# Expert phase software-pipelined: the output finishing and scatter of each unit deferred into the following unit's trip

A Trainium2 kernel in raw Bass, reviewed for correctness before it was run.

## The reference

~~~python
import numpy as np
import jax
import jax.numpy as jnp
def _softmax(x, axis=-1):
    return jax.nn.softmax(x, axis=axis)
def _gelu(x):
    return jax.nn.gelu(x, approximate=True)
def _silu(x):
    return jax.nn.silu(x)
def _sigmoid(x):
    return jax.nn.sigmoid(x)
def _layernorm(x, axis=-1, eps=1e-05):
    m = jnp.mean(x, axis=axis, keepdims=True)
    v = jnp.var(x, axis=axis, keepdims=True)
    return (x - m) / jnp.sqrt(v + eps)
def _scatter_add(tgt, idx, src, axis=0):
    return tgt.at[idx].add(src)
def _segment_sum(src, seg, n):
    return jax.ops.segment_sum(src, seg, n)
kernel_name = 'mk_gnn_ffn_d1_gnn_r64_27c195'
def setup_inputs(seed: int=0):
    np.random.seed(seed)
    _w = jnp.asarray
    def _rec_inputs():
        import jax
        import jax.numpy as jnp
        _gk = jax.random.key(seed)
        x = -0.0003713 + 1 * jax.random.normal(jax.random.fold_in(_gk, 1), (50000, 256), jnp.float32)
        src = jax.random.randint(jax.random.fold_in(_gk, 2), (25000,), 0, 50000, jnp.int32)
        dst = jax.random.randint(jax.random.fold_in(_gk, 3), (25000,), 0, 50000, jnp.int32)
        _o = jnp.argsort(dst, stable=True)
        src = src[_o]
        dst = dst[_o]
        edge_weight = 0.00107675 + 0.999702 * jax.random.normal(jax.random.fold_in(_gk, 12), (25000,), jnp.float32)
        return (x, src, dst, edge_weight)
    x, src, dst, edge_weight = _rec_inputs()
    def _L0_gnn_setup():
        import jax, jax.numpy as jnp
        import numpy as np
        N = 50000
        NNZ = 12500
        D = 256
        key = jax.random.key(seed)
        k1, k2, k3, k4 = jax.random.split(key, 4)
        m = jax.random.normal(k1, (N, D), dtype=jnp.float32)
        row = jnp.sort(jax.random.randint(k2, (NNZ,), 0, N))
        col = jax.random.randint(k3, (NNZ,), 0, N)
        vals = jax.random.normal(k4, (NNZ,), dtype=jnp.float32)
        return {'m': m, 'row': row, 'col': col, 'vals': vals}
    _L0_gnn_all = _L0_gnn_setup()
    _L0_gnn_in = {k: v for k, v in _L0_gnn_all.items() if k in ()}
    del _L0_gnn_all
    def _L0_ffn_setup():
        import math
        import jax, jax.numpy as jnp
        import numpy as np
        CAPACITY_FACTOR = 1.25
        key = jax.random.key(seed)
        ks = jax.random.split(key, 5)
        B, L, D, F, E = (8, 128, 256, 1024, 8)
        h = jax.random.normal(ks[0], (B, L, D), dtype=jnp.float32)
        gate_w = jax.random.normal(ks[1], (D, E), dtype=jnp.float32) * 0.02
        gate_b = jnp.zeros((E,), dtype=jnp.float32)
        w1 = jax.random.normal(ks[2], (E, D, F), dtype=jnp.float32) * (1.0 / math.sqrt(D))
        b1 = jnp.zeros((E, F), dtype=jnp.float32)
        w2 = jax.random.normal(ks[3], (E, F, D), dtype=jnp.float32) * (1.0 / math.sqrt(F))
        b2 = jnp.zeros((E, D), dtype=jnp.float32)
        return {'h': h, 'gate_w': gate_w, 'gate_b': gate_b, 'w1': w1, 'b1': b1, 'w2': w2, 'b2': b2}
    _L0_ffn_all = _L0_ffn_setup()
    _L0_ffn_in = {k: v for k, v in _L0_ffn_all.items() if k in ('gate_w', 'gate_b', 'w1', 'b1', 'w2', 'b2')}
    del _L0_ffn_all
    return {'x': x, 'src': src, 'dst': dst, 'edge_weight': edge_weight, 'L0_ffn_gate_w': _L0_ffn_in['gate_w'], 'L0_ffn_gate_b': _L0_ffn_in['gate_b'], 'L0_ffn_w1': _L0_ffn_in['w1'], 'L0_ffn_b1': _L0_ffn_in['b1'], 'L0_ffn_w2': _L0_ffn_in['w2'], 'L0_ffn_b2': _L0_ffn_in['b2']}
def reference(x, src, dst, edge_weight, L0_ffn_gate_w, L0_ffn_gate_b, L0_ffn_w1, L0_ffn_b1, L0_ffn_w2, L0_ffn_b2):
    import jax
    import jax.numpy as jnp
    def _L0_gnn_ref(m, row, col, vals):
        import jax, jax.numpy as jnp
        import numpy as np
        N = 50000
        NNZ = 12500
        D = 256
        H = m.astype(jnp.float16)
        v = vals.astype(jnp.float16)
        msgs = H[col] * v[:, None]
        out = jax.ops.segment_sum(msgs, row, num_segments=N)
        return out.astype(m.dtype)
    def _L0_ffn_ref(h, gate_w, gate_b, w1, b1, w2, b2):
        import math
        import jax, jax.numpy as jnp
        import numpy as np
        CAPACITY_FACTOR = 1.25
        B, L, D = h.shape
        E = gate_w.shape[1]
        T = B * L
        C = max(1, math.ceil(CAPACITY_FACTOR * T / E))
        x = h.reshape(T, D)
        logits = x @ gate_w + gate_b
        probs = jax.nn.softmax(logits, axis=-1)
        idx = jnp.argmax(probs, axis=-1)
        prb = jnp.take_along_axis(probs, idx[:, None], axis=1)[:, 0]
        one_hot = jax.nn.one_hot(idx, E, dtype=jnp.float32)
        pos = (jnp.cumsum(one_hot, axis=0) * one_hot).sum(-1).astype(jnp.int32) - 1
        kept = pos < C
        pos_safe = jnp.where(kept, pos, C)
        buf = jnp.zeros((E, C, D), dtype=h.dtype).at[idx, pos_safe].set(x, mode='drop')
        hmid = jax.nn.relu(jnp.einsum('ecd,edf->ecf', buf, w1) + b1[:, None, :])
        ybuf = jnp.einsum('ecf,efd->ecd', hmid, w2) + b2[:, None, :]
        pos_g = jnp.minimum(pos, C - 1)
        y_tok = ybuf[idx, pos_g] * (prb * kept)[:, None]
        y = y_tok.reshape(B, L, D)
        y = jnp.nan_to_num(y, nan=0.0, posinf=10000.0, neginf=-10000.0)
        return y
    x = x + _L0_gnn_ref(_layernorm(x, axis=-1), src, dst, edge_weight)
    x = x + _L0_ffn_ref(_layernorm(x, axis=-1)[None], L0_ffn_gate_w, L0_ffn_gate_b, L0_ffn_w1, L0_ffn_b1, L0_ffn_w2, L0_ffn_b2)[0]
    return x
_drawn_inputs = setup_inputs
def setup_inputs(seed=0):
    import zlib
    import numpy as np
    out = dict(_drawn_inputs(seed))
    spreads = {'L0_ffn_gate_b': (0.0, 0.1), 'L0_ffn_b1': (0.0, 0.742), 'L0_ffn_b2': (0.0, 0.524)}
    factors = {}
    for name, (base, spread) in spreads.items():
        noise = np.random.default_rng([zlib.crc32(name.encode()), seed]).standard_normal(out[name].shape)
        drawn = base * np.exp(spread * noise) if base else spread * noise
        out[name] = jnp.asarray(drawn.astype(out[name].dtype))
    for name, factor in factors.items():
        out[name] = (out[name] * factor).astype(out[name].dtype)
    return out
~~~

## The kernel before

This version passed the check below.

Parts that the change does not touch are left out, as marked.

~~~python
import math
from contextlib import ExitStack
import concourse.bass as bass
from concourse import mybir
ALU = mybir.AluOpType
ACT = mybir.ActivationFunctionType
AX = mybir.AxisListType
F32 = mybir.dt.float32
F32R = mybir.dt.float32r
F16 = mybir.dt.float16
I32 = mybir.dt.int32
U8 = mybir.dt.uint8
P = 128
G = 8
STEP = G * P
EPS = 1e-5
CAPACITY_FACTOR = 1.25
FLAG = float(1 << 20)
MEAN, RSTD, TOKEN, LOGIT = 0, 1, 2, 3
RING = 8
AGGS = 4
class Count:
# ... lines 23 to 29 left out
HOLD = 8
INPUTS = 4
# ... lines 32 to 39 left out
def edge_and_constants(nc, ctx, t):
    x, src, dst, weight = t["x"], t["src"], t["dst"], t["weight"]
    agg = t["agg"]
    N, D = x.shape
    M = src.shape[0]
    S = -(-M // STEP)
    LAST = S - 1
    REPEATED = S * STEP - M
# ... lines 48 to 50 left out
    def sb(name, shape, dt):
        return ctx.enter_context(nc.sbuf_tensor(name, shape, dt))
    def sem(name):
        return ctx.enter_context(nc.semaphore(name))
# ... lines 55 to 78 left out
    ps_sum = ctx.enter_context(nc.psum_tensor("ps_sum", [P, G, D], F32))
    ps_cnt = ctx.enter_context(nc.psum_tensor("ps_cnt", [P, 512], F32))
# ... lines 81 to 99 left out
    BANKS = G * D // 512
    PER_BANK = G // BANKS
# ... lines 102 to 104 left out
    ZEROS = agg_v.shape[0]
    assert S // HOLD >= 2
    with nc.Block() as block:
        @block.sync
        def _(sp):
# ... lines 110 to 114 left out
            def load(i, r):
                s, h = HOLD * i + r, r % INPUTS
                b = base_of(i, r)
                sp.dma_start(dst_col[:, r, :], row_view(dst[bass.ds(b, STEP)])).then_inc(dst_loaded[r], 16)
                if not (isinstance(i, int) and s < INPUTS):
                    sp.wait_ge(edge_done, s + 1 - INPUTS)
                sp.dma_start(src_col[:, h, :], row_view(src[bass.ds(b, STEP)])).then_inc(idx_loaded[h], 16)
                sp.dma_start(w_col[:, h, :], row_view(weight[bass.ds(b, STEP)])).then_inc(idx_loaded[h], 16)
                sp.dma_start(src_row[:, h, :], src[bass.ds(b, STEP)].partition_broadcast(P))\
                    .then_inc(idx_loaded[h], 16)
# ... lines 125 to 132 left out
            WF = raw.shape[1] // 2
# ... lines 134 to 139 left out
        def _(pool):
# ... lines 141 to 175 left out
            HEAD = HOLD * G
            SPREAD = S * G - HEAD
# ... lines 178 to 188 left out
        def _(act):
            act.wait_ge(set_up, 2)
            def normalise(i, r):
                s, h, q = HOLD * i + r, r % 2, r % INPUTS
                act.wait_ge(stats_ready, s + 1)
# ... lines 194 to 216 left out
        def _(v):
# ... lines 218 to 223 left out
            SET, PER = 1, 6
# ... lines 225 to 229 left out
            def body(i, r):
# ... lines 231 to 258 left out
                v.scalar_tensor_tensor(out=offset[:, h, :], in0=mv[:, h, :, 0], scalar=-1.0, in1=rstd[:, h, :],
                                       op0=ALU.mult, op1=ALU.mult).then_inc(scale_ready, 1)
                masks(h, q, range(G // 2 + 1, G)).then_inc(step, n.inc())
                v.wait_ge(step, n.now())
# ... lines 263 to 272 left out
                v.scalar_tensor_tensor(out=shift[:], in0=ps_cnt[:, 0:G], scalar=0.5, in1=shift[:],
                                       op0=ALU.is_gt, op1=ALU.mult).then_inc(step, n.inc())
                v.wait_ge(step, n.now())
                if not (isinstance(i, int) and i == 0):
                    v.wait_ge(added[r], 16 * G * i)
                v.tensor_tensor(target[:, r, :], shift[:], srcf[:, h, :], ALU.add).then_inc(edge_done, 1)
                assert n.n == PER, n.n
            steps(v, S, HOLD, body)
# ... lines 281 to 304 left out
def route_tokens(nc, ctx, t):
    x, agg, slots, out = t["x"], t["agg"], t["slots"], t["out"]
    gate_w, gate_b = t["gate_w"], t["gate_b"]
    N, D = x.shape
    E = gate_w.shape[1]
    KD = D // P
    W = slots.shape[1]
    C, QUEUE, UNIT, UMAX = t["C"], t["QUEUE"], t["UNIT"], t["UMAX"]
    S = -(-N // STEP)
    LAST = S - 1
    REPEATED = S * STEP - N
# ... lines 316 to 323 left out
    def sb(name, shape, dt):
        return ctx.enter_context(nc.sbuf_tensor(name, shape, dt))
    def sem(name):
        return ctx.enter_context(nc.semaphore(name))
# ... lines 328 to 335 left out
    BLANK = blank.shape[1] * P
# ... lines 337 to 362 left out
    ps_A = ctx.enter_context(nc.psum_tensor("ps_A", [P, G, D], F32))
    ps_T = ctx.enter_context(nc.psum_tensor("ps_T", [P, 2, 4, P], F32))
    ps_L = ctx.enter_context(nc.psum_tensor("ps_L", [P, 512], F32))
    ps_R = ctx.enter_context(nc.psum_tensor("ps_R", [P, 512], F32))
# ... lines 367 to 411 left out
    BANKS = G * KD * P // 512
    PER_BANK = G * KD // BANKS
    LEAD = 3
    with nc.Block() as block:
# ... lines 416 to 459 left out
        def _(pool):
            pool.iota(token_i[:], [[1, G]], base=0, channel_multiplier=G).then_inc(pool_set, 1)
            pool.iota(expert_i[:], [[1, E]], base=0, channel_multiplier=0).then_inc(pool_set, 1)
            pool.iota(bound_i[:], [[0, E], [UNIT, UMAX]], base=0, channel_multiplier=0).then_inc(pool_set, 1)
            pool.memset(fresh[:], 1.0).then_inc(pool_set, 1)
            pool.memset(upto[:], 1.0).then_inc(pool_set, 1)
# ... lines 466 to 471 left out
            PIECE = 512
            parts = [slice(c, c + PIECE) for c in range(0, raw.shape[1], PIECE)]
            for part in parts:
                last = pool.tensor_copy(whi[:, 0, part], raw[:, part])
            last.then_inc(split, 1)
            pool.wait_ge(split, 1)
            for part in parts:
                last = pool.tensor_tensor(wlo[:, 0, part], raw[:, part], whi[:, 0, part].bitcast(F32), ALU.subtract)
            last.then_inc(split, 1)
            def body(i, r):
                s = RING * i + r
# ... lines 483 to 494 left out
        def _(act):
# ... lines 496 to 513 left out
            def body(i, r):
# ... lines 515 to 520 left out
                act.nop(nofuse=True)
                def normalise(k):
                    for g in range(k * G // BANKS, (k + 1) * G // BANKS):
                        last = act.activation(h[:, q, g, :], x1[:, r, g, :], ACT.Identity,
# ... lines 525 to 629 left out
        def _(v):
# ... lines 631 to 637 left out
            v.wait_ge(step, 1)
            v.tensor_scalar(prefer[:], expert[:], -1.0, float(E), ALU.mult, ALU.add).then_inc(step, 1)
            v.wait_ge(step, 2)
            v.tensor_copy(token[:, 0, :], token_i[:]).then_inc(vector_set, 1)
            v.memset(blank[:], 0.0).then_inc(blank_set, 1)
            v.wait_ge(blank_set, 1)
            v.memset(blank[:, :, TOKEN:TOKEN + 1].bitcast(I32), 1 << 20).then_inc(blank_set, 1)
            v.wait_ge(b1_turned, 1)
            v.tensor_copy(b1c[:], ps_L[:, 0:B1]).then_inc(b1_ready, 1)
            SET = 2
            def add(i, r):
                s = RING * i + r
                v.wait_ge(agg_up, s + 1)
                v.wait_ge(x_loaded[r], 16 * (i + 1))
                v.tensor_tensor(x1[:, r], ps_A[:], x1[:, r], ALU.add).then_inc(x1_ready, 1)
            def statistics(i, r):
                s = RING * i + r
# ... lines 655 to 665 left out
            def scales(i, r):
# ... lines 667 to 673 left out
                v.scalar_tensor_tensor(out=shift[:, q, :], in0=rec[:, r, :, MEAN], scalar=-1.0,
                                       in1=rec[:, r, :, RSTD], op0=ALU.mult, op1=ALU.mult).then_inc(norm_ready, 1)
            def choice(i, r):
                s = RING * i + r
# ... lines 678 to 687 left out
                v.scalar_tensor_tensor(out=cand[:], in0=less, scalar=0.0,
                                       in1=prefer[:].unsqueeze(1).broadcast_to([P, G, E]),
                                       op0=ALU.is_equal, op1=ALU.mult).then_inc(chosen, n.inc())
                v.wait_ge(chosen, n.now())
                v.tensor_reduce(best[:, q, :], cand[:], AX.X, ALU.max).then_inc(chosen, n.inc())
# ... lines 693 to 701 left out
            def slot(i, r):
# ... lines 703 to 708 left out
                v.tensor_tensor(place[:, q], ranks,
                                place[:, 1 - q, G, :].unsqueeze(1).broadcast_to([P, G + 1, E]),
                                ALU.add).then_inc(placed, n.inc())
                v.wait_ge(placed, n.now())
                v.tensor_tensor(own[:], place[:, q, 0:G, :], hot[:, q], ALU.mult).then_inc(placed, n.inc())
                v.wait_ge(placed, n.now())
                v.tensor_reduce(where[:], own[:], AX.X, ALU.add).then_inc(placed, n.inc())
                v.wait_ge(placed, n.now())
                v.tensor_scalar(full[:], where[:], float(C), FLAG, ALU.is_ge, ALU.mult)
                v.scalar_tensor_tensor(out=where[:], in0=best[:, q, :], scalar=-float(QUEUE), in1=where[:],
                                       op0=ALU.mult, op1=ALU.add).then_inc(placed, n.inc())
                v.wait_ge(placed, n.now())
                assert n.n == 4
                if last_step:
                    v.tensor_tensor(full[:], full[:], stale[:], ALU.add).then_inc(placed, 1)
                    v.wait_ge(placed, n.now() + 1)
                v.scalar_tensor_tensor(out=slot_i[:, r, :], in0=where[:], scalar=float(E * QUEUE), in1=full[:],
                                       op0=ALU.add, op1=ALU.add).then_inc(slot_ready, 1)
            def body(i, r):
                s = RING * i + r
# ... lines 729 to 742 left out
            slot(n, 0)
            n = Count(S + SET)
            v.wait_ge(slot_ready, S)
            v.tensor_scalar(queued[:], place[0:1, LAST % 2, G, :], float(C), None, ALU.min).then_inc(step, n.inc())
            v.wait_ge(step, n.now())
            v.scalar_tensor_tensor(out=filled[:], in0=expert[0:1, :], scalar=float(QUEUE), in1=queued[:],
                                   op0=ALU.mult, op1=ALU.add)
            v.tensor_tensor(over[:], queued[:].unsqueeze(2).broadcast_to([1, E, UMAX]), bound_i[:], ALU.is_gt)\
                .then_inc(step, n.inc())
            v.wait_ge(step, n.now())
            v.tensor_reduce(count[:], over[:], AX.X, ALU.add).then_inc(step, n.inc())
            v.tensor_scalar(queued[:], queued[:], -float(UNIT // 2), None, ALU.add).then_inc(step, n.inc())
            v.wait_ge(step, n.now())
            v.tensor_tensor(beyond[:], queued[:].unsqueeze(2).broadcast_to([1, E, UMAX]), bound_i[:], ALU.is_gt)\
                .then_inc(step, n.inc())
            v.tensor_scalar(wholes[:], count[:], -1.0, 1.0, ALU.add, ALU.max).then_inc(step, n.inc())
            v.memset(begin[:], 0.0)
            v.wait_ge(step, n.now())
            v.tensor_reduce(halves[:], beyond[:], AX.X, ALU.add).then_inc(step, n.inc())
            v.wait_ge(step, n.now())
            v.scalar_tensor_tensor(out=halves[:], in0=halves[:], scalar=2.0, in1=count[:],
                                   op0=ALU.add, op1=ALU.subtract).then_inc(step, n.inc())
            v.wait_ge(step, n.now())
            v.scalar_tensor_tensor(out=count[:], in0=halves[:], scalar=1.0, in1=wholes[:],
                                   op0=ALU.max, op1=ALU.add).then_inc(step, n.inc())
            v.wait_ge(step, n.now())
            for e in range(E):
                v.tensor_tensor(begin[:, e + 1:e + 2], count[:, e:e + 1], begin[:, e:e + 1], ALU.add)\
                    .then_inc(step, n.inc())
                v.wait_ge(step, n.now())
            v.tensor_tensor(wholes[:], wholes[:], begin[:, 0:E], ALU.add).then_inc(step, n.inc())
            v.tensor_scalar(offset[:], expert[0:1, :], float(QUEUE), None, ALU.mult).then_inc(step, n.inc())
            v.wait_ge(step, n.now())
            v.scalar_tensor_tensor(out=offset[:], in0=begin[:, 0:E], scalar=-float(UNIT), in1=offset[:],
                                   op0=ALU.mult, op1=ALU.add).then_inc(step, n.inc())
            v.wait_ge(step, n.now())
            v.scalar_tensor_tensor(out=half_at[:], in0=wholes[:], scalar=float(UNIT // 2), in1=offset[:],
                                   op0=ALU.mult, op1=ALU.add).then_inc(step, n.inc())
            v.wait_ge(step, n.now())
            v.tensor_copy(first_unit[:], begin[:])
            v.tensor_copy(half_unit[:], wholes[:])
            v.tensor_copy(half_row[:], half_at[:])
            v.tensor_copy(first_row[:], offset[:])
            v.tensor_copy(first_blank[:], filled[:]).then_inc(counts_ready, 1)
def run_experts(nc, ctx, t):
    slots, out = t["slots"], t["out"]
    w1, w2, b2 = t["w1"], t["w2"], t["b2"]
    first_unit, first_row, first_blank = t["first_unit"], t["first_row"], t["first_blank"]
    half_unit, half_row = t["half_unit"], t["half_row"]
    E, D, F = w1.shape
    N = out.shape[0]
    W = slots.shape[1]
    QUEUE, UNIT, UMAX = t["QUEUE"], t["UNIT"], t["UMAX"]
    KD, KF = D // P, F // P
    SUB = UNIT // P
    WF = KD * F
    assert KF * D == WF and E >= 6 and E % 2 == 0
    BLANK = UNIT + UNIT // 2
    HUGE = 1e4
    LEAD, KEEP = 3, 4
    def sb(name, shape, dt):
        return ctx.enter_context(nc.sbuf_tensor(name, shape, dt))
    def sem(name):
        return ctx.enter_context(nc.semaphore(name))
    raw, whi, wlo = t["raw"], t["whi"], t["wlo"]
    b1c = t["b1c"]
    b1e = sb("b1e", [P, KF], F32)
    b2b = sb("b2b", [P, E, D], F32)
    b2e = sb("b2e", [P, D], F32)
    rec = sb("u_rec", [P, SUB, W], F32)
    own = sb("own_rec", [P, KEEP, SUB, W], F32)
    scales = sb("scales", [P, SUB, 2], F32)
    x1 = sb("u_x1", [P, SUB, D], F32)
    keep = sb("keep", [P, KEEP, SUB, D], F32)
    blank = t["blank"]
    token = sb("u_token", [P, SUB], I32)
    hn = sb("hn", [P, SUB, D], F32)
    xhi = sb("xhi", [P, KD, UNIT], F32R)
    xlo = sb("xlo", [P, KD, UNIT], F32R)
    hm = sb("hm", [P, KF, UNIT], F32)
    hhi = sb("hhi", [P, KF, UNIT], F32R)
    hlo = sb("hlo", [P, KF, UNIT], F32R)
    ex = sb("ex", [P, SUB, E], F32)
    total = sb("total", [P, SUB], F32)
    prob = sb("prob", [P, SUB], F32)
    y = sb("y", [P, SUB, D], F32)
    low = sb("low", [P, SUB, D], F32)
    finite = sb("finite", [P, SUB, D], U8)
    yo = sb("yo", [P, SUB, D], F32)
    ident = t["ident"]
    ps_T = ctx.enter_context(nc.psum_tensor("u_T", [P, KD, UNIT], F32))
    ps_H = ctx.enter_context(nc.psum_tensor("u_H", [P, 2, UNIT], F32))
    ps_Y = ctx.enter_context(nc.psum_tensor("u_Y", [P, SUB, 512], F32))
    b2_loaded = sem("b2_loaded")
    blanked = sem("blanked")
    x1_clear = sem("x1_clear")
    b1_own = sem("b1_own")
    b2_own = sem("b2_own")
    raw_loaded = sem("raw_loaded")
    split = sem("split")
    rec_loaded = sem("rec_loaded")
    gathered = sem("u_gathered")
    y_sent = sem("y_sent")
    y_clear = sem("y_clear")
    hn_ready = sem("hn_ready")
    ex_ready = sem("ex_ready")
    prob_ready = sem("prob_ready")
    turned = sem("u_turned")
    xhi_ready = sem("xhi_ready")
    x_ready = sem("x_ready")
    first_done = sem("first_done")
    relu_done = sem("relu_done")
    hhi_ready = sem("hhi_ready")
    hid_ready = sem("hid_ready")
    second_done = sem("second_done")
    y_read = sem("y_read")
    y_ready = sem("y_ready")
    kept = sem("u_kept")
    scales_ready = sem("scales_ready")
    step = sem("u_step")
    SEED = dict(y_clear=1, kept=1, prob_ready=1, hid_ready=KF, y_read=1, y_ready=KEEP,
                split=2)
    w1_at = lambda w, b, k, f: w[:, b, k * F + f * P:k * F + (f + 1) * P]
    w2_at = lambda w, b, f: w[:, b, WF + f * D:WF + (f + 1) * D]
    def experts(eng, body):
        def one(e, buf):
            begin = eng.value_load(first_unit[0:1, bass.ds(e, 1)], min_val=0, max_val=(E - 1) * (UMAX + 1))
            end = eng.value_load(first_unit[0:1, bass.ds(e + 1, 1)], min_val=1, max_val=E * (UMAX + 1))
            body(e, buf, begin, end)
        one(0, 0)
        with eng.Fori(0, (E - 4) // 2) as q:
            one(2 * q + 1, 1)
            one(2 * q + 2, 0)
        for e in range(E - 3, E):
            one(e, e % 2)
    def units(eng, e, begin, end, unit):
        half = eng.value_load(half_unit[0:1, bass.ds(e, 1)], min_val=1, max_val=E * (UMAX + 1))
        with eng.Fori(begin, half) as u:
            unit(u, SUB)
        with eng.Fori(half, end) as u:
            unit(u, SUB // 2)
    with nc.Block() as block:
        @block.sync
        def _(sp):
            def blank_behind(e):
                row = sp.value_load(first_blank[0:1, bass.ds(e, 1)], min_val=0, max_val=E * QUEUE - BLANK)
                sp.dma_start(slots[bass.ds(row, BLANK), :].rearrange("(p s) w -> p s w", p=P), blank[:])\
                    .then_inc(blanked, 16)
            def load(u, row):
                sp.dma_start(rec[:], slots[bass.ds(row, UNIT), :].rearrange("(s p) w -> p s w", p=P))\
                    .then_inc(rec_loaded, 16)
            def expert(e, buf, begin, end):
# ... lines 895 to 897 left out
                if not (isinstance(e, int) and e == E - 1):
                    blank_behind(e + 1)
                at = sp.value_load(first_row[0:1, bass.ds(e, 1)], min_val=0, max_val=E * QUEUE - UNIT)
                def unit(u, row):
                    sp.wait_ge(kept, u + SEED["kept"])
                    sp.nop(nofuse=True)
                    load(u, row.with_bounds(min_val=0, max_val=E * QUEUE - UNIT))
                    sp.wait_ge(rec_loaded, 16 * (u + 1))
                    sp.nop(nofuse=True)
                half = sp.value_load(half_unit[0:1, bass.ds(e, 1)], min_val=1, max_val=E * (UMAX + 1))
                half_at = sp.value_load(half_row[0:1, bass.ds(e, 1)], min_val=0, max_val=E * QUEUE - UNIT)
                with sp.Fori(begin, half) as u:
                    unit(u, u * UNIT + at)
# ... lines 911 to 913 left out
            experts(sp, expert)
            last_unit = sp.value_load(first_unit[0:1, E:E + 1], min_val=E, max_val=E * (UMAX + 1))
            for extra in range(LEAD):
                sp.wait_ge(kept, last_unit + (extra + SEED["kept"]))
                sp.nop(nofuse=True)
                load(last_unit + extra, 0)
                sp.wait_ge(rec_loaded, 16 * (last_unit + (extra + 1)))
                sp.nop(nofuse=True)
        @block.gpsimd
        def _(pool):
            def load_weights(e):
                pool.dma_start(raw[:, 0:WF].rearrange("p (k f) -> p k f", k=KD),
                               w1[bass.ds(e, 1)].rearrange("o (k p) f -> (o p) k f", p=P)).then_inc(raw_loaded, 16)
                pool.dma_start(raw[:, WF:2 * WF].rearrange("p (k d) -> p k d", k=KF),
                               w2[bass.ds(e, 1)].rearrange("o (k p) d -> (o p) k d", p=P)).then_inc(raw_loaded, 16)
            PIECE = 512
            parts = [slice(c, c + PIECE) for c in range(0, 2 * WF, PIECE)]
            def split_weights(e, buf):
                pool.wait_ge(raw_loaded, 32 * e)
                pool.nop(nofuse=True)
                for part in parts:
                    last = pool.tensor_copy(whi[:, buf, part], raw[:, part])
                last.then_inc(split, 1)
                pool.wait_ge(split, 2 * e + 1)
                for part in parts:
                    last = pool.tensor_tensor(wlo[:, buf, part], raw[:, part], whi[:, buf, part].bitcast(F32),
                                              ALU.subtract)
                last.then_inc(split, 1)
            pool.sem_inc(y_clear, SEED["y_clear"])
            pool.sem_inc(split, SEED["split"])
            pool.memset(x1[:], 0.0).then_inc(x1_clear, 1)
            pool.wait_ge(x1_clear, 1)
            def gather(u):
                pool.wait_ge(rec_loaded, 16 * (u + 1))
                pool.nop(nofuse=True)
                pool.wait_ge(kept, u + SEED["kept"])
                pool.nop(nofuse=True)
                for s in range(SUB):
                    pool.indirect_dma_start(
                        out=x1[:, s, :], out_offset=None, in_=out[:, :],
                        in_offset=bass.IndirectOffsetOnAxis(ap=rec[:, s, TOKEN:TOKEN + 1].bitcast(I32), axis=0),
                        bounds_check=N - 1, oob_is_err=False,
                    ).then_inc(gathered, 16)
            for first in range(LEAD):
                gather(first)
            load_weights(1)
            def expert(e, buf, begin, end):
                if not (isinstance(e, int) and e == E - 1):
                    split_weights(e + 1, 1 - buf)
                if not (isinstance(e, int) and e >= E - 2):
                    pool.wait_ge(split, 2 * (e + 2))
                    pool.nop(nofuse=True)
                    load_weights(e + 2)
                def unit(u, subs):
                    gather(u + LEAD)
                    pool.wait_ge(y_ready, u + 1 + SEED["y_ready"])
                    pool.nop(nofuse=True)
                    for s in range(subs):
                        pool.indirect_dma_start(
                            out=out[:, :], out_offset=bass.IndirectOffsetOnAxis(ap=token[:, s:s + 1], axis=0),
                            in_=yo[:, s, :], in_offset=None, bounds_check=N - 1, oob_is_err=False,
                        ).then_inc(y_sent, 16 * SUB // subs)
                    pool.wait_ge(y_sent, 16 * SUB * (u + 1))
                    pool.nop(nofuse=True)
                    pool.sem_inc(y_clear, 1)
                units(pool, e, begin, end, unit)
            experts(pool, expert)
            last_unit = pool.value_load(first_unit[0:1, E:E + 1], min_val=E, max_val=E * (UMAX + 1))
            pool.wait_ge(gathered, 16 * SUB * (last_unit + LEAD))
            pool.nop(nofuse=True)
        @block.scalar
        def _(act):
            act.sem_inc(kept, SEED["kept"])
            def hold(u):
                act.wait_ge(gathered, 16 * SUB * (u + 1))
                if not isinstance(u, int):
                    act.wait_ge(y_ready, u + (1 - KEEP + SEED["y_ready"]))
                    act.nop(nofuse=True)
                act.activation(own[:, u % KEEP], rec[:], ACT.Copy)
                act.activation(keep[:, u % KEEP], x1[:], ACT.Copy).then_inc(kept, 1)
            def upper(u):
                act.wait_ge(turned, u + 1)
                act.activation(xhi[:], ps_T[:], ACT.Copy).then_inc(xhi_ready, 1)
            def expert(e, buf, begin, end):
                act.activation(b1e[:], b1c[:, bass.ds(e * KF, KF)], ACT.Copy).then_inc(b1_own, 1)
                act.wait_ge(b1_own, e + 1)
                act.nop(nofuse=True)
                def unit(u, subs):
                    cols = slice(0, subs * P)
                    act.wait_ge(kept, u + 1 + SEED["kept"])
                    act.wait_ge(prob_ready, u + SEED["prob_ready"])
                    act.nop(nofuse=True)
                    act.activation(ex[:], own[:, u % KEEP, :, LOGIT:LOGIT + E], ACT.Exp).then_inc(ex_ready, 1)
                    for f in range(KF):
                        act.wait_ge(first_done, KF * u + (f + 1))
                        act.wait_ge(hid_ready, KF * u + (f + 1 - KF + SEED["hid_ready"]))
                        act.activation(hm[:, f, cols], ps_H[:, f % 2, cols], ACT.Relu, bias=b1e[:, f:f + 1])\
                            .then_inc(relu_done, 1)
                        act.wait_ge(relu_done, KF * u + (f + 1))
                        act.activation(hhi[:, f, cols], hm[:, f, cols], ACT.Copy).then_inc(hhi_ready, 1)
                    upper(u + 1)
# ... lines 1015 to 1020 left out
        @block.vector
        def _(v):
            for name, s in (("hid_ready", hid_ready), ("prob_ready", prob_ready), ("y_read", y_read),
                            ("y_ready", y_ready)):
                v.sem_inc(s, SEED[name])
            PER = 6
            def normalise(u):
                v.wait_ge(kept, u + 1 + SEED["kept"])
                if not isinstance(u, int):
                    v.nop(nofuse=True)
                v.tensor_copy(scales[:], own[:, u % KEEP, :, MEAN:RSTD + 1]).then_inc(scales_ready, 1)
                v.wait_ge(scales_ready, u + 1)
                if not (isinstance(u, int) and u == 0):
                    v.wait_ge(turned, u)
                for s in range(SUB):
                    last = v.tensor_scalar(hn[:, s, :], keep[:, u % KEEP, s, :], scales[:, s, 0:1],
                                           scales[:, s, 1:2], ALU.subtract, ALU.mult)
                last.then_inc(hn_ready, 1)
            def lower(u):
                v.wait_ge(xhi_ready, u + 1)
                v.tensor_tensor(xlo[:], ps_T[:], xhi[:].bitcast(F32), ALU.subtract).then_inc(x_ready, 1)
            def expert(e, buf, begin, end):
                v.tensor_copy(b2e[:], b2b[:, bass.ds(e, 1), :].rearrange("p o d -> p (o d)")).then_inc(b2_own, 1)
                v.wait_ge(b2_own, e + 1)
                v.nop(nofuse=True)
                def unit(u, subs):
                    cols = slice(0, subs * P)
                    c = Count(u * PER)
                    for f in range(KF):
                        v.wait_ge(hhi_ready, KF * u + (f + 1))
                        v.tensor_tensor(hlo[:, f, cols], hm[:, f, cols], hhi[:, f, cols].bitcast(F32), ALU.subtract)\
                            .then_inc(hid_ready, 1)
                    v.wait_ge(ex_ready, u + 1)
                    v.tensor_reduce(total[:], ex[:], AX.X, ALU.add).then_inc(step, c.inc())
                    lower(u + 1)
                    normalise(u + 2)
                    v.wait_ge(step, c.now())
                    v.reciprocal(prob[:], total[:]).then_inc(prob_ready, 1)
                    v.wait_ge(second_done, u + 1)
                    used = slice(0, subs)
                    for s in range(subs):
                        last = v.tensor_tensor(y[:, s, :], ps_Y[:, s, 0:D], b2e[:], ALU.add)
                    last.then_inc(y_read, 1)
                    v.wait_ge(prob_ready, u + 1 + SEED["prob_ready"])
                    v.wait_ge(y_read, u + 1 + SEED["y_read"])
                    for s in range(subs):
                        last = v.tensor_scalar(y[:, s, :], y[:, s, :], prob[:, s:s + 1], None, ALU.mult)
                    last.then_inc(step, c.inc())
                    v.wait_ge(step, c.now())
                    v.tensor_scalar(finite[:, used], y[:, used], 0.0, 0.0, ALU.mult, ALU.is_equal)
                    v.tensor_scalar(low[:, used], y[:, used], 0.0, -HUGE, ALU.is_lt, ALU.mult).then_inc(step, c.inc())
                    v.wait_ge(y_clear, u + SEED["y_clear"])
                    v.tensor_copy(token[:], own[:, u % KEEP, :, TOKEN].bitcast(I32))
                    v.tensor_scalar(yo[:, used], y[:, used], 0.0, HUGE, ALU.is_gt, ALU.mult).then_inc(step, c.inc())
                    v.wait_ge(step, c.now())
                    v.tensor_tensor(yo[:, used], yo[:, used], low[:, used], ALU.add).then_inc(step, c.inc())
                    v.wait_ge(step, c.now())
                    v.nop(nofuse=True)
                    v.copy_predicated(yo[:, used], finite[:, used], y[:, used]).then_inc(step, c.inc())
                    v.wait_ge(step, c.now())
                    v.tensor_tensor(yo[:, used], yo[:, used], keep[:, u % KEEP, used], ALU.add).then_inc(y_ready, 1)
                    assert c.n == PER, c.n
                units(v, e, begin, end, unit)
            normalise(0)
            lower(0)
            normalise(1)
            v.wait_ge(b2_loaded, 16)
            experts(v, expert)
        @block.tensor
        def _(pe):
            def transposes(u):
                pe.wait_ge(hn_ready, u + 1)
                if not isinstance(u, int):
                    pe.wait_ge(x_ready, u)
                for s in range(SUB):
                    for k in range(KD):
                        last = pe.transpose(ps_T[:, k, s * P:(s + 1) * P], hn[:, s, k * P:(k + 1) * P], ident[:])
                last.then_inc(turned, 1)
            transposes(0)
            pe.wait_ge(x_ready, 1)
            def expert(e, buf, begin, end):
                pe.wait_ge(split, 2 * (e + 1))
                pe.nop(nofuse=True)
                def unit(u, subs):
                    cols = slice(0, subs * P)
                    for f in range(KF):
                        if f >= 2:
                            pe.wait_ge(relu_done, KF * u + (f - 1))
                        passes = [(w, a, k) for k in range(KD) for w, a in ((whi, xhi), (whi, xlo), (wlo, xhi))]
                        for j, (w, a, k) in enumerate(passes):
# ... lines 1111 to 1113 left out
                    transposes(u + 1)
                    pe.wait_ge(y_read, u + SEED["y_read"])
                    for f in range(KF):
                        pe.wait_ge(hid_ready, KF * u + (f + 1 + SEED["hid_ready"]))
                        if f == KF - 2:
                            pe.wait_ge(x_ready, u + 2)
                            pe.nop(nofuse=True)
                        for s in range(subs):
                            rows = slice(s * P, (s + 1) * P)
                            for j, (a, w) in enumerate(((hhi, whi), (hhi, wlo), (hlo, whi))):
                                last = pe.matmul(ps_Y[:, s, 0:D], a[:, f, rows], w2_at(w, buf, f),
                                                 start=(f == 0 and j == 0), stop=(f == KF - 1 and j == 2))
                    last.then_inc(second_done, 1)
                units(pe, e, begin, end, unit)
            experts(pe, expert)
def build_program(nc, x, src, dst, edge_weight, gate_w, gate_b, w1, b1, w2, b2, out):
    N, D = x.shape
    E = gate_w.shape[1]
    C = max(1, math.ceil(CAPACITY_FACTOR * N / E))
    UNIT = 4 * P
    UMAX = -(-C // UNIT)
    QUEUE = (UMAX + 1) * UNIT
    W = LOGIT + E
    AGG = -(-(N + STEP) // (16 * P)) * (16 * P)
    t = dict(x=x, src=src, dst=dst, weight=edge_weight, gate_w=gate_w, gate_b=gate_b, w1=w1, b1=b1,
             w2=w2, b2=b2, out=out, C=C, QUEUE=QUEUE, UNIT=UNIT, UMAX=UMAX)
    t["agg"] = nc.dram_tensor("agg", (AGG, D), F16, kind="Internal").ap()
    t["slots"] = nc.dram_tensor("slots", (E * QUEUE, W), F32, kind="Internal").ap()
    with ExitStack() as outer:
        t["ident"] = outer.enter_context(nc.sbuf_tensor("ident", [P, P], F32))
        t["before"] = outer.enter_context(nc.sbuf_tensor("before", [P, P], F16))
        t["ones"] = outer.enter_context(nc.sbuf_tensor("ones", [P, P], F16))
        t["eps"] = outer.enter_context(nc.sbuf_tensor("eps", [P, 1], F32))
        for name, n in (("first_unit", E + 1), ("first_row", E), ("first_blank", E),
                        ("half_unit", E), ("half_row", E)):
            t[name] = outer.enter_context(nc.sbuf_tensor(name, [1, n], I32))
        WF = w1.shape[1] * w1.shape[2] // P
        t["raw"] = outer.enter_context(nc.sbuf_tensor("raw", [P, 2 * WF], F32))
        t["blank"] = outer.enter_context(nc.sbuf_tensor("blank", [P, (UNIT + UNIT // 2) // P, W], F32))
        t["b1c"] = outer.enter_context(nc.sbuf_tensor("b1c", [P, w1.shape[0] * w1.shape[2] // P], F32))
        with ExitStack() as ctx:
            edge_and_constants(nc, ctx, t)
        t["whi"] = outer.enter_context(nc.sbuf_tensor("whi", [P, 2, 2 * WF], F32R))
        t["wlo"] = outer.enter_context(nc.sbuf_tensor("wlo", [P, 2, 2 * WF], F32R))
# ... lines 1158 to 1160 left out
_INS = ["x", "src", "dst", "edge_weight", "L0_ffn_gate_w", "L0_ffn_gate_b", "L0_ffn_w1", "L0_ffn_b1",
        "L0_ffn_w2", "L0_ffn_b2"]
def kernel(**inputs):
# ... lines 1164 to 1169 left out
    for name in _INS:
        a = _np.ascontiguousarray(inputs[name])
        arrays[f"in_{name}"] = a
        args.append(nc.dram_tensor(f"in_{name}", a.shape, _mybir.dt.from_np(a.dtype), kind="ExternalInput").ap())
    out = nc.dram_tensor("out_x", inputs["x"].shape, _mybir.dt.float32, kind="ExternalOutput").ap()
# ... lines 1175 to 1178 left out
~~~

## The change

The change takes the output tail of a unit (NaN and infinity clean-up, residual add, scatter) off the path between `second_done` and the next unit. Vector now runs it as `finish_previous` inside the following unit's trip, while TensorE is busy with that unit's second layer, and the pool queue scatters with `send_previous` one unit late. A dummy predecessor (zero `y`, zero `keep`, out-of-range tokens) fills the first trip, and one extra call after the loops drains the last unit. Half units are finished at full width, with the unused token columns set to an out-of-range index so that the scatter drops them.

~~~diff
--- before.py
+++ after.py
@@ -815,8 +815,9 @@
     x1 = sb("u_x1", [P, SUB, D], F32)
     keep = sb("keep", [P, KEEP, SUB, D], F32)
     blank = t["blank"]
     token = sb("u_token", [P, SUB], I32)
+    nobody = sb("nobody", [P, SUB], I32)
     hn = sb("hn", [P, SUB, D], F32)
     xhi = sb("xhi", [P, KD, UNIT], F32R)
     xlo = sb("xlo", [P, KD, UNIT], F32R)
     hm = sb("hm", [P, KF, UNIT], F32)
@@ -859,10 +860,11 @@
     y_ready = sem("y_ready")
     kept = sem("u_kept")
     scales_ready = sem("scales_ready")
     step = sem("u_step")
-    SEED = dict(y_clear=1, kept=1, prob_ready=1, hid_ready=KF, y_read=1, y_ready=KEEP,
-                split=2)
+    SEED = dict(y_clear=1, kept=1, prob_ready=1, hid_ready=KF, y_read=1, y_ready=KEEP - 1,
+                split=2, step=1)
+    NOBODY = 1 << 20
     w1_at = lambda w, b, k, f: w[:, b, k * F + f * P:k * F + (f + 1) * P]
     w2_at = lambda w, b, f: w[:, b, WF + f * D:WF + (f + 1) * D]
     def experts(eng, body):
         def one(e, buf):
@@ -956,8 +958,18 @@
                     ).then_inc(gathered, 16)
             for first in range(LEAD):
                 gather(first)
             load_weights(1)
+            def send_previous(u, subs):
+                pool.wait_ge(y_ready, u + 1 + SEED["y_ready"])
+                pool.nop(nofuse=True)
+                for s in range(subs):
+                    pool.indirect_dma_start(
+                        out=out[:, :], out_offset=bass.IndirectOffsetOnAxis(ap=token[:, s:s + 1], axis=0),
+                        in_=yo[:, s, :], in_offset=None, bounds_check=N - 1, oob_is_err=False,
+                    ).then_inc(y_sent, 16 * SUB // subs)
+                pool.wait_ge(y_sent, 16 * SUB * (u + 1))
+                pool.nop(nofuse=True)
             def expert(e, buf, begin, end):
                 if not (isinstance(e, int) and e == E - 1):
                     split_weights(e + 1, 1 - buf)
                 if not (isinstance(e, int) and e >= E - 2):
@@ -965,30 +977,23 @@
                     pool.nop(nofuse=True)
                     load_weights(e + 2)
                 def unit(u, subs):
                     gather(u + LEAD)
-                    pool.wait_ge(y_ready, u + 1 + SEED["y_ready"])
-                    pool.nop(nofuse=True)
-                    for s in range(subs):
-                        pool.indirect_dma_start(
-                            out=out[:, :], out_offset=bass.IndirectOffsetOnAxis(ap=token[:, s:s + 1], axis=0),
-                            in_=yo[:, s, :], in_offset=None, bounds_check=N - 1, oob_is_err=False,
-                        ).then_inc(y_sent, 16 * SUB // subs)
-                    pool.wait_ge(y_sent, 16 * SUB * (u + 1))
-                    pool.nop(nofuse=True)
+                    send_previous(u, SUB)
                     pool.sem_inc(y_clear, 1)
                 units(pool, e, begin, end, unit)
             experts(pool, expert)
             last_unit = pool.value_load(first_unit[0:1, E:E + 1], min_val=E, max_val=E * (UMAX + 1))
+            send_previous(last_unit, SUB // 2)
             pool.wait_ge(gathered, 16 * SUB * (last_unit + LEAD))
             pool.nop(nofuse=True)
         @block.scalar
         def _(act):
             act.sem_inc(kept, SEED["kept"])
             def hold(u):
                 act.wait_ge(gathered, 16 * SUB * (u + 1))
                 if not isinstance(u, int):
-                    act.wait_ge(y_ready, u + (1 - KEEP + SEED["y_ready"]))
+                    act.wait_ge(y_ready, u + (2 - KEEP + SEED["y_ready"]))
                     act.nop(nofuse=True)
                 act.activation(own[:, u % KEEP], rec[:], ACT.Copy)
                 act.activation(keep[:, u % KEEP], x1[:], ACT.Copy).then_inc(kept, 1)
             def upper(u):
@@ -1038,55 +1043,67 @@
                 last.then_inc(hn_ready, 1)
             def lower(u):
                 v.wait_ge(xhi_ready, u + 1)
                 v.tensor_tensor(xlo[:], ps_T[:], xhi[:].bitcast(F32), ALU.subtract).then_inc(x_ready, 1)
+            def finish_previous(u, c, subs):
+                used = slice(0, subs)
+                old = (u + (KEEP - 1)) % KEEP
+                v.wait_ge(step, u * PER + SEED["step"])
+                v.tensor_scalar(finite[:, used], y[:, used], 0.0, 0.0, ALU.mult, ALU.is_equal)
+                v.tensor_scalar(low[:, used], y[:, used], 0.0, -HUGE, ALU.is_lt, ALU.mult).then_inc(step, c.inc())
+                v.wait_ge(y_clear, u + SEED["y_clear"])
+                v.tensor_copy(token[:], own[:, old, :, TOKEN].bitcast(I32))
+                v.tensor_scalar(yo[:, used], y[:, used], 0.0, HUGE, ALU.is_gt, ALU.mult).then_inc(step, c.inc())
+                v.wait_ge(step, c.now())
+                v.tensor_tensor(yo[:, used], yo[:, used], low[:, used], ALU.add).then_inc(step, c.inc())
+                v.wait_ge(step, c.now())
+                v.nop(nofuse=True)
+                v.copy_predicated(yo[:, used], finite[:, used], y[:, used]).then_inc(step, c.inc())
+                v.wait_ge(step, c.now())
+                v.tensor_tensor(yo[:, used], yo[:, used], keep[:, old, used], ALU.add).then_inc(y_ready, 1)
             def expert(e, buf, begin, end):
                 v.tensor_copy(b2e[:], b2b[:, bass.ds(e, 1), :].rearrange("p o d -> p (o d)")).then_inc(b2_own, 1)
                 v.wait_ge(b2_own, e + 1)
                 v.nop(nofuse=True)
                 def unit(u, subs):
                     cols = slice(0, subs * P)
-                    c = Count(u * PER)
+                    c = Count(u * PER + SEED["step"])
                     for f in range(KF):
                         v.wait_ge(hhi_ready, KF * u + (f + 1))
                         v.tensor_tensor(hlo[:, f, cols], hm[:, f, cols], hhi[:, f, cols].bitcast(F32), ALU.subtract)\
                             .then_inc(hid_ready, 1)
                     v.wait_ge(ex_ready, u + 1)
                     v.tensor_reduce(total[:], ex[:], AX.X, ALU.add).then_inc(step, c.inc())
                     lower(u + 1)
-                    normalise(u + 2)
                     v.wait_ge(step, c.now())
                     v.reciprocal(prob[:], total[:]).then_inc(prob_ready, 1)
+                    finish_previous(u, c, SUB)
+                    normalise(u + 2)
                     v.wait_ge(second_done, u + 1)
-                    used = slice(0, subs)
                     for s in range(subs):
                         last = v.tensor_tensor(y[:, s, :], ps_Y[:, s, 0:D], b2e[:], ALU.add)
                     last.then_inc(y_read, 1)
+                    if subs < SUB:
+                        v.tensor_copy(own[:, u % KEEP, subs:SUB, TOKEN].bitcast(I32), nobody[:, subs:SUB])
                     v.wait_ge(prob_ready, u + 1 + SEED["prob_ready"])
                     v.wait_ge(y_read, u + 1 + SEED["y_read"])
                     for s in range(subs):
                         last = v.tensor_scalar(y[:, s, :], y[:, s, :], prob[:, s:s + 1], None, ALU.mult)
                     last.then_inc(step, c.inc())
-                    v.wait_ge(step, c.now())
-                    v.tensor_scalar(finite[:, used], y[:, used], 0.0, 0.0, ALU.mult, ALU.is_equal)
-                    v.tensor_scalar(low[:, used], y[:, used], 0.0, -HUGE, ALU.is_lt, ALU.mult).then_inc(step, c.inc())
-                    v.wait_ge(y_clear, u + SEED["y_clear"])
-                    v.tensor_copy(token[:], own[:, u % KEEP, :, TOKEN].bitcast(I32))
-                    v.tensor_scalar(yo[:, used], y[:, used], 0.0, HUGE, ALU.is_gt, ALU.mult).then_inc(step, c.inc())
-                    v.wait_ge(step, c.now())
-                    v.tensor_tensor(yo[:, used], yo[:, used], low[:, used], ALU.add).then_inc(step, c.inc())
-                    v.wait_ge(step, c.now())
-                    v.nop(nofuse=True)
-                    v.copy_predicated(yo[:, used], finite[:, used], y[:, used]).then_inc(step, c.inc())
-                    v.wait_ge(step, c.now())
-                    v.tensor_tensor(yo[:, used], yo[:, used], keep[:, u % KEEP, used], ALU.add).then_inc(y_ready, 1)
                     assert c.n == PER, c.n
                 units(v, e, begin, end, unit)
+            v.memset(y[:], 0.0)
+            v.memset(keep[:, KEEP - 1], 0.0)
+            v.memset(nobody[:], NOBODY)
+            v.memset(own[:, KEEP - 1, :, TOKEN:TOKEN + 1].bitcast(I32), NOBODY).then_inc(step, SEED["step"])
             normalise(0)
             lower(0)
             normalise(1)
             v.wait_ge(b2_loaded, 16)
             experts(v, expert)
+            last_unit = v.value_load(first_unit[0:1, E:E + 1], min_val=E, max_val=E * (UMAX + 1))
+            c = Count(last_unit * PER + SEED["step"])
+            finish_previous(last_unit, c, SUB // 2)
         @block.tensor
         def _(pe):
             def transposes(u):
                 pe.wait_ge(hn_ready, u + 1)
~~~

## The check

The check is the build for the chip, then a run in the instruction-level simulator with its race detector on. The run must end, and the outputs must be finite and agree with the reference within bounds. The ways it can end:

A. it passes
B. a data race: two accesses to the same memory (SBUF, PSUM or DRAM) that nothing orders, a PSUM bank conflict among them
C. a semaphore race: a wait that different increments can meet, or an increment or clear that is not ordered with a wait and can change what the wait sees
D. deadlock or hang: instructions wait on each other for ever, whether the build finds the cycle, the simulator stops, or the run times out
E. NaN or inf turns up in an output or on the way
F. wrong values: finite, but they differ from the reference by more than the check allows
G. a read of memory that was never written or still holds another tile's data, or an access out of bounds
H. the build refuses the kernel: no space, an operand or instruction that the hardware rules do not allow, or a check of the builder such as low-precision accumulation
I. the chip stops the program with an error

## The review, before the run

**Semaphore counts.**
- `step`: the prologue gives 1. Each trip gives 6: the `total` reduce, four in `finish_previous`, and the `y` multiply. The entry wait `u * PER + SEED["step"]` is the multiply of trip u-1. The drain starts from `last_unit * 6 + 1`, which matches.
- `y_ready`: seed 3, so it is u+4 after `finish_previous(u)`. Pool waits for u+4. `hold(u)` waits for u+2-4+3 = u+1, which is `finish_previous(u-3)`, the last reader of slot u-4. This is correct.
- `y_clear`: seed 1 plus one per pool trip. Vector waits for u+1, so `send_previous(u-1)` has ended before `token` and `yo` are rewritten. The drain needs last_unit+1 and gets it.
- `y_sent`: 64 per call. The drain gives 2 × 32 = 64.

**Deadlock.** `finish_previous(u)` needs pool trip u-1, which needs `finish_previous(u-1)` and `hold(u+1)`. `normalise(u+2)` needs `hold(u+2)`, which needs `finish_previous(u-1)`. No cycle appears.

**Buffers on Vector.**
- `y` is read by `copy_predicated`, which is waited on through `step` before `y` is rewritten.
- `own[:, u % KEEP, subs:SUB, TOKEN]` is written after `ex_ready` and read next trip behind the `step` wait. `hold(u+4)` overwrites that slot only after `finish_previous(u+1)`.
- The memsets of `keep[:, 3]` and `own[:, 3]` touch no slot that the first three holds use, and `hold(3)` waits for `finish_previous(0)`.

**Initialisation and shapes.** `y`, `keep[:, 3]`, the token column and `nobody` are set before use. Every expert ends in one or two half units, because `count` adds at least 1 to `wholes`, so draining with `SUB // 2` is right. Stale `y[:, 2:4]` is finite data whose token 1<<20 exceeds N-1, and blank slots already use that index.

**Weight buffers, the least trusted place.** `split_weights(e + 1, 1 - buf)` opens expert e on the pool engine. It overwrites `whi[:, 1 - buf]` and `wlo[:, 1 - buf]`, which TensorE used for expert e-1. Its only entry wait is `pool.wait_ge(raw_loaded, 32 * e)`, which concerns the DMA into `raw`.

In the old version TensorE's release came indirectly. The pool's last trip of expert e-1 waited on `y_ready` for that same unit, and Vector raised it after `v.wait_ge(second_done, u + 1)`. Every matmul of expert e-1 was therefore ordered before the split.

Now let L be the last unit of expert e-1. The pool's last trip runs `send_previous(L, SUB)`, which waits for `finish_previous(L)`. Vector executes that before `v.wait_ge(second_done, u + 1)` in trip L. Its latest satisfied `second_done` wait is for L-1.

Other paths to the pool:
- `lower(L+1)` goes through `xhi_ready` and `turned` and proves only that `transposes(L+1)` finished. That precedes the second layer of L in TensorE's order.
- `kept` proves holds, which depend on gathers and `y_ready`, and what `act` waited for ahead of them, in trip L up to `first_done` and `turned`; these precede the second layer of L in TensorE's order.
- `y_sent` is the pool's own DMA.

None of these covers the second-layer matmuls of unit L, which read `w2_at(w, buf, f)` from `whi` and `wlo`.

The first case is e = 1. `split_weights(2, 0)` writes columns 0:4096 of buffer 0 while unit L of expert 0 may still read columns 2048:4096. TensorE even holds f = 6 and 7 back until `x_ready` from `lower(L+1)`, so at least 12 matmuls start after that point. Expert 0's split fills unused buffer 1 and is safe.

Simulated timing may well let TensorE finish first, because Vector's tail and the scatter take several microseconds. Wrong values are therefore unlikely, but no semaphore orders the write after the read. A detector that goes by ordering must report it.

**Other weight traffic.** `raw` reloads stay behind `split`, and TensorE's `split` wait still covers the read after the write.

**Build.** Indices such as `(u + 3) % 4` follow forms already in use. The new tile takes 16 bytes per partition.

A 8%, B 82%, C 2%, D 2%, E 1%, F 2%, G 1%, H 2%, I 0%.
Forecast: B

## The result

The version failed with a data race.

~~~text
RaceCondition: Single-core race (core 0)
WRITE(whi) without proper synchronization with prior op READ(whi) which is PE instruction #7179, but this WRITE is only synchronized with PE instructions through #7173.
Prior Instruction I-15578 :  PE Matmult out=[dt.float32@u_Y_set+512:[[2048, 128], [1, 256]]] in=[dt.float32r@whi_set+2048:[[8192, 128], [1, 256]], dt.float32r@hlo_set+128:[[4096, 128], [1, 128]]] start_tensor_calc=False stop_tensor_calc=False tile_size=(128, 128) tile_position=(0, 0) 
Current Instruction I-10834 :  PL TensorCopy out=[dt.float32r@whi_set+2048:[[8192, 128], [1, 512]]] in=[dt.float32@raw_set+2048:[[4096, 128], [1, 512]]] 
~~~

## The repair

A later version passed the same check. Against the failing version:

~~~diff
--- before.py
+++ after.py
@@ -965,18 +965,21 @@
                 for s in range(subs):
                     pool.indirect_dma_start(
                         out=out[:, :], out_offset=bass.IndirectOffsetOnAxis(ap=token[:, s:s + 1], axis=0),
                         in_=yo[:, s, :], in_offset=None, bounds_check=N - 1, oob_is_err=False,
                     ).then_inc(y_sent, 16 * SUB // subs)
                 pool.wait_ge(y_sent, 16 * SUB * (u + 1))
                 pool.nop(nofuse=True)
             def expert(e, buf, begin, end):
                 if not (isinstance(e, int) and e == E - 1):
+                    if not (isinstance(e, int) and e == 0):
+                        pool.wait_ge(second_done, begin)
+                        pool.nop(nofuse=True)
                     split_weights(e + 1, 1 - buf)
                 if not (isinstance(e, int) and e >= E - 2):
                     pool.wait_ge(split, 2 * (e + 2))
                     pool.nop(nofuse=True)
                     load_weights(e + 2)
                 def unit(u, subs):
                     gather(u + LEAD)
                     send_previous(u, SUB)
                     pool.sem_inc(y_clear, 1)
~~~

## Why

**The fault.** The diff moves the finish and scatter of a unit one trip later, and with them goes the order that kept pool's refill of the weight buffers behind the second-layer reads of an expert's last unit. Pool opens expert e with `split_weights(e + 1, 1 - buf)`. That refills the half of `whi` and `wlo` that expert e-1 used. Its entry wait, `pool.wait_ge(raw_loaded, 32 * e)`, covers only the DMA into `raw`.

Call the last unit of expert e-1 L. Before the change, pool's trip L waited for that unit's own `y_ready`. Vector raised it after `v.wait_ge(second_done, u + 1)`, so every second-layer matmul of L had finished before pool reached the split.

After the change, pool's trip L calls `send_previous(L, SUB)` and waits for the `y_ready` raised by `finish_previous(u, c, SUB)`. In Vector's code that call stands before `v.wait_ge(second_done, u + 1)` of the same trip. What Vector has by then seen of `second_done` ends at unit L-1.

The newest TensorE event pool inherits for L is `transposes(u + 1)`. It arrives through `turned`, `xhi_ready`, `lower(u + 1)` and then `y_ready`. TensorE issues those transposes before the second layer of L, so no matmul of that layer is covered.

**The message.** A row of `whi` holds 2 × 4096 = 8192 elements, so offset 2048 is buffer 0, column `WF`. The write of 512 columns is the fifth of the eight pieces of `whi`. The first four cover the w1 columns, whose first-layer readers precede the transposes. This piece covers the w2 columns of f = 0 and f = 1.

The read is 256 columns at the same offset, so f = 0. `hlo_set+128` and `u_Y_set+512` both give s = 1. The `hlo` operand gives j = 2, and both tensor-calc flags being False fits f = 0, j = 2.

In a half unit f = 0 has 2 × 3 = 6 matmuls, and this is the sixth. The distance from #7173 to #7179 is also six. If each matmul counts as one instruction, the covered point lies just before the second layer, where the last transpose stands.

**The repair.** The line that cures it is `pool.wait_ge(second_done, begin)`. `second_done` has no seed and rises once per unit, on the last second-layer matmul. `begin` is the first unit of expert e, so the value `begin` means that units 0 to begin-1 are done, L included. The first-layer reads of those units stand earlier in TensorE's order, and the `wlo` writes follow in the same pool stream. One wait therefore covers both buffers and both layers.

This is real ordering and does not merely quiet the detector. The guard for `e == 0` only skips a wait that needs nothing: that split fills buffer 1, which no expert has used yet. The `pool.nop(nofuse=True)` follows a pattern that the file uses after many waits with register values; the order between the engines comes from the semaphore wait. No line of the deferred tail is altered, so the `step`, `y_ready` and `y_clear` arithmetic passed as it stood.

The new wait closes no cycle. By then Vector has run `lower(L+1)`, which gives the `x_ready` that TensorE needs at f = KF - 2, and it has raised `hid_ready` for L. TensorE needs nothing further from pool to finish L.

**Not settled.** Buffer 0 is refilled at odd e, but the message does not say at which expert it fired. It also does not show whether any matmul read new weights. The printed result holds no comparison of values.

## On a chip

Yes, it could do harm: nothing in the code keeps pool's copies from overwriting w2 columns that TensorE still has to read, and the last unit of an expert would then multiply by a later expert's weights and give finite, wrong rows. This rests on the code and on the Trainium skill, "Trainium Architecture — The Big Picture", which says that the engines run independently and that unsynchronised access to one memory is a real hazard. Whether pool would overtake TensorE on a chip is not run.

## The review in hindsight

The review was right, in the letter and in the cause. The deciding step was to ask what had released `whi` and `wlo` in the old version, although no line of the diff names either buffer. It found that "TensorE's release came indirectly", through `y_ready` behind `v.wait_ge(second_done, u + 1)`. It then saw that `finish_previous(L)` now runs before that wait in trip L.

It went on to close the other routes to pool. Its remark that `lower(L+1)` "proves only that `transposes(L+1)` finished" fits the gap of six instructions in the message. It also named columns 2048:4096 of buffer 0, where the reported write and read fall.

Its guess that TensorE may finish first in simulated time is neither confirmed nor refuted by the message.

## What to carry to other kernels

When a wait or the work behind it is moved a trip later, list every buffer whose reuse that wait ordered through a chain, including buffers that the diff never names. For each engine that overwrites a double buffer, find the semaphore that proves the last reader of the previous round finished, and redo the chain with the new trip numbers. Where the release was only a side effect of another handshake, wait directly on the reader's own completion semaphore, as the repair does with `second_done`.
